# A change to a kernel

A Trainium2 kernel in raw Bass. Each change is traced through the code before it is run; then its result is given, and at the end why.

## The inputs

From the reference program:

~~~python
kernel_name = 'mk_xattn_ffn_d2_seqx_r8_7a8386'
~~~

The reference program's inputs, by name, type and shape:

~~~text
x: float32 [8, 128, 128]
ctx_768: float32 [8, 128, 96]
L0_xattn_Wq: float32 [128, 512]
L0_xattn_Wk: float32 [96, 512]
L0_xattn_Wv: float32 [96, 512]
L0_xattn_Wo: float32 [512, 128]
L0_xattn_bo: float32 [128]
L0_ffn_Wg: float32 [128, 8]
L0_ffn_W1: float32 [8, 128, 256]
L0_ffn_W2: float32 [8, 128, 256]
L0_ffn_W3: float32 [8, 256, 128]
L1_xattn_Wq: float32 [128, 128]
L1_xattn_bq: float32 [128]
L1_xattn_Wk: float32 [96, 128]
L1_xattn_bk: float32 [128]
L1_xattn_Wv: float32 [96, 128]
L1_xattn_bv: float32 [128]
L1_xattn_Wo: float32 [128, 128]
L1_xattn_bo: float32 [128]
L1_ffn_k0: bool [256, 512]
L1_ffn_k1: bool [512, 512]
L1_ffn_k2: bool [512, 128]
L1_ffn_s0: float32 []
L1_ffn_s1: float32 []
L1_ffn_s2: float32 []
~~~

## The kernel

This version passes the check below. Parts that the changes do not touch are left out, as marked.

~~~python
from contextlib import ExitStack
import concourse.bass as bass
from concourse import mybir
F32 = mybir.dt.float32
F32R = mybir.dt.float32r
I32 = mybir.dt.int32
U32 = mybir.dt.uint32
U8 = mybir.dt.uint8
ALU = mybir.AluOpType
ACT = mybir.ActivationFunctionType
X = mybir.AxisListType.X
P = 128
NB = 8
NP = NB // 2
TG = 512
NT = NB * P // TG
C = 128
# ... lines 18 to 21 left out
NC0 = I0 // P
# ... lines 23 to 30 left out
RSQRT_SEED = 0x5F3759DF
def f32(ap):
    return ap.bitcast(F32)
def program(nc, a, out):
    with ExitStack() as ctx:
        def sb(name, shape, dt=F32):
            return ctx.enter_context(nc.sbuf_tensor(name, shape, dt))
        def sem(name):
            return ctx.enter_context(nc.semaphore(name))
        x_sb = sb("x_sb", [P, NB, C])
        ctx_sb = sb("ctx_sb", [P, NB, CK])
        ident = sb("ident", [P, P])
        ones = sb("ones", [P, P])
        zero = sb("zero", [P, 1])
        warm = sb("warm", [P, 1])
        ctxT = sb("ctxT", [CK1, NB * P])
        ctxT_hi = sb("ctxT_hi", [CK1, NB * P], F32R)
        ctxT_lo = sb("ctxT_lo", [CK1, NB * P], F32R)
        stats = sb("stats", [P, NB, 6])
        meanvar = sb("meanvar", [P, NB, 2])
        ve = sb("ve", [P, NB])
# ... lines 52 to 58 stand in the diff
        w_raw = sb("w_raw", [P, 2, I0])
        wq0, wk0, w12 = w_raw[:, 0, :], w_raw[0:CK, 1, :], w_raw
        wq0_hi = sb("wq0_hi", [C, I0], F32R)
        wq0_lo = sb("wq0_lo", [C, I0], F32R)
        wk0_hi = sb("wk0_hi", [CK1, I0], F32R)
        wk0_lo = sb("wk0_lo", [CK1, I0], F32R)
        wv0 = sb("wv0", [CK, I0])
        wo0 = sb("wo0", [P, NC0, C])
        bo0 = sb("bo0", [P, C])
        kT0 = sb("kT0", [P, NC0, NB * P])
        v0 = sb("v0", [P, NB, I0])
        q_z = sb("q_z", [P, 2, NC0, 2 * P])
# ... lines 71 to 107 left out
        ones_r = sb("ones_r", [2, TG], F32R)
        block_of = sb("block_of", [P, 4])
        row_i = sb("row_i", [P, 1], I32)
        bit_i = sb("bit_i", [P, 3], I32)
        is_lo = sb("is_lo", [P, 3])
        sign = sb("sign", [P, 3])
        part = sb("part", [P, 2, TG], F32R)
# ... lines 115 to 122 left out
        k0_i = sb("k0_i", [P, 2, F1 // 4], I32)
        k1_i = sb("k1_i", [P, F1 // P, F2 // 4], I32)
        k2_i = sb("k2_i", [P, F2 // P, C // 4], I32)
# ... lines 126 to 129 left out
        scale = sb("scale", [P, 3])
        scale2 = sb("scale2", [P, 3])
        h_c = sb("h_c", [P, 2, F1 // P, TG], F32R)
# ... lines 133 to 141 left out
        sh1T = probsT[:, :, :, :].rearrange("p j (a h) k -> p (j a) (h k)", a=2)
        h_a = k_bd[:, :, :, :, :].rearrange("p s g h k -> p s g (h k)")
        h_b = k_st[:, :, :].rearrange("p (s g) (u n) -> p s (g u) n", s=2, u=2)
        D_ORDER = ([(0, 0, m) for m in range(4)] + [(1, 0, 0), (1, 0, 1), (1, 0, 2), (0, 1, 0), (0, 1, 1), (0, 1, 2),
                    (0, 1, 3), (1, 0, 3)] + [(1, 1, m) for m in range(4)] + [(2, 0, 0), (2, 1, 0)])
        h_at = {(0, 0): h_a, (0, 1): h_b, (1, 0): h_c, (1, 1): h_a}
        yT = oT[:, :, :]
        fin = o_sb[:, :, :]
# ... lines 150 to 156 stand in the diff
        stored = sem("stored")
        const_ok, zeros_ok, split_w0, split_w1, masks = (sem(n) for n in (
            "const_ok", "zeros_ok", "split_w0", "split_w1", "masks"))
# ... lines 160 to 167 stand in the diff
                                    "oT_ps", "oT", "wo", "x"))
        g_T, g_lT, g_ps, g_lg, g_top, g_idx, g_f, g_d, g_e, g_s, g_w, g_pick, g_sel, g_ok = (
            sem("g_" + n) for n in ("T", "lT", "ps", "lg", "top", "idx", "f", "d", "e", "s", "w", "pick", "sel", "ok"))
        b_hi, b_lo, b_h, b_g, b_silu, b_u, b_y, b_acc = (
            sem("b_" + n) for n in ("hi", "lo", "h", "g", "silu", "u", "y", "acc"))
        k1_ps, k1_part, k1_st, v1_ps, v1_ok = (sem(n) for n in ("k1_ps", "k1_part", "k1_st", "v1_ps", "v1_ok"))
        c_q_ps, c_part, c_q, c_k, c_qs, c_v, c_s, c_max, c_sub, c_exp, c_pt_ps, c_pt, c_o, c_ov, c_ovT, c_rs, c_norm, \
            c_oT_ps, c_oT, c_wo, c_x = (
                sem("c_" + n) for n in ("q_ps", "part", "q", "k", "qs", "v", "s", "max", "sub", "exp", "pt_ps", "pt", "o",
                                        "ov", "ovT", "rs", "norm", "oT_ps", "oT", "wo", "x"))
        d_w, d_ps, d_relu_a, d_relu_v, d_yT, d_hi, d_lo, d_lo_p, d_y, d_yT_ps, d_x = (
            sem("d_" + n) for n in ("w", "ps", "relu_a", "relu_v", "yT", "hi", "lo", "lo_p", "y", "yT_ps", "x"))
# ... lines 180 to 192 left out
        def _(sp):
            sp.dma_start(ctx_sb[:, :, :], A["ctx_768"].rearrange("b t c -> t b c")).then_inc(ld_ctx, 16)
            sp.dma_start(wv0[:, :], A["L0_xattn_Wv"]).then_inc(ld_v0, 16)
            sp.dma_start(x_sb[:, :, :], A["x"].rearrange("b t c -> t b c")).then_inc(ld_x, 16)
# ... lines 197 to 205 left out
            for dst, src in ((k0_i[:, :, :], A["L1_ffn_k0"].rearrange("(k p) c -> p k c", p=P)),
                             (k1_i[:, :, :], A["L1_ffn_k1"].rearrange("(k p) c -> p k c", p=P)),
                             (k2_i[:, :, :], A["L1_ffn_k2"].rearrange("(k p) c -> p k c", p=P)),
                             (scale[:, 0:1], row(A["L1_ffn_s0"], P)), (scale[:, 1:2], row(A["L1_ffn_s1"], P)),
                             (scale[:, 2:3], row(A["L1_ffn_s2"], P))):
# ... lines 211 to 226 left out
            for t in range(NT):
                sp.wait_ge(d_x, t + 1)
                sp.dma_start(out[t * 4:t * 4 + 4].rearrange("b t c -> t b c"),
                             fin[:, t, :].rearrange("p (b c) -> p b c", c=C)).then_inc(stored, 16)
            sp.wait_ge(stored, 16 * NT)
        @block.gpsimd
        def _(pool):
            step = [0]
            def chain(ins):
# ... lines 236 to 241 stand in the diff
            pool.affine_select(out=ident[:, :], in_=ident[:, :], compare_op=ALU.not_equal, fill=1.0, base=0,
                               pattern=[[-1, P]], channel_multiplier=1).then_inc(const_ok, 1)
            pool.wait_ge(const_ok, 2)
            pool.memset(ctxT[CK:CK1, :], 1.0).then_inc(const_ok, 1)
            pool.wait_ge(const_ok, 3)
            pool.memset(q_z[:, :, :, :], 0.0).then_inc(zeros_ok, 1)
            chain(pool.iota(iota_e[:, :, :], [[0, NB], [1, E]], base=0, channel_multiplier=0,
                            allow_small_or_imprecise_dtypes=True))
            pool.iota(row_i[:, :], [[0, 1]], base=0, channel_multiplier=1).then_inc(const_ok, 1)
            pool.wait_ge(ld_w0, 16 * 5)
            for w, hi, lo in ((wk0, wk0_hi, wk0_lo), (wq0, wq0_hi, wq0_lo)):
                rows = w.shape[0]
                chain(pool.tensor_copy(hi[0:rows, :], w))
                pool.tensor_tensor(lo[0:rows, :], w, f32(hi[0:rows, :]), ALU.subtract).then_inc(split_w0, 1)
            pool.wait_ge(ld_x, 16)
            for b in range(NB):
                pool.wait_ge(ln_xn, b + 1)
                pool.tensor_tensor(x_sb[:, b, :], x_sb[:, b, :], bo0[:, :], ALU.add).then_inc(xb0, 1)
            pool.wait_ge(ld_w1, 16 * 8)
            def split_repeated(w, hi, lo):
                chain(pool.tensor_copy(stacked(hi), repeated(w)))
                pool.tensor_tensor(stacked(lo), repeated(w), stacked(f32(hi)), ALU.subtract).then_inc(split_w1, 1)
            pool.wait_ge(k0_ps, NC0 * NT)
            split_repeated(wk1, wk1_hi, wk1_lo)
            pool.memset(f32(ones_r[:, :]), 1.0).then_inc(split_w1, 1)
            chain(pool.memset(block_of[:, :], 1.0))
            chain(pool.affine_select(out=block_of[:, :], in_=block_of[:, :], compare_op=ALU.is_ge, fill=0.0, base=0,
                                     pattern=[[-32, 4]], channel_multiplier=1))
            chain(pool.affine_select(out=block_of[:, :], in_=block_of[:, :], compare_op=ALU.is_ge, fill=0.0, base=31,
                                     pattern=[[32, 4]], channel_multiplier=-1))
            def split_expert(e, buf):
                pool.wait_ge(ld_up[buf], (e - buf) * 16 + 32)
                if not isinstance(e, int) or e >= 2:
                    pool.wait_ge(b_g, e * 4 - 4)
                pool.tensor_tensor(w12_hi[:, buf, :], w12[:, buf, :], zero[:, :].to_broadcast([P, 2 * HID]),
                                   ALU.add).then_inc(b_hi, 1)
                pool.wait_ge(b_hi, e + 1)
                pool.tensor_tensor(w12_lo[:, buf, :], w12[:, buf, :], f32(w12_hi[:, buf, :]), ALU.subtract).then_inc(b_lo, 1)
            split_expert(0, 0)
            split_expert(1, 1)
            pool.wait_ge(ld_d, 16 * 6)
            pool.tensor_scalar(d1_w[:, :, :], k1_u[:, :, :], 2.0, -1.0, ALU.mult, ALU.add).then_inc(d_w, 1)
# ... lines 284 to 289 stand in the diff
            for j in range(2):
                pool.wait_ge(zeros_ok, 2 + j)
                for half in range(2):
                    pool.memset(diagonal(j, half, 64), 1.0).then_inc(zeros_ok, 1)
            with pool.Fori(1, E // 2) as i:
                for buf in range(2):
                    split_expert(i * 2 + buf, buf)
            def stage_k(b, j):
                keys = f32(k_st[:, :, bass.ds(b * P, P)]).unsqueeze(2).to_broadcast([P, NG, 4, P])
                blocks = block_of[:, :].unsqueeze(1).unsqueeze(3).to_broadcast([P, NG, 4, P])
                pool.tensor_tensor(k_bd[:, j, :, :, :], keys, blocks, ALU.mult).then_inc(c_k, 1)
            def stage_q(b, j):
                pool.tensor_copy(q_st[:, j, :, :], f32(q_all[:, :, bass.ds(b * P, P)])).then_inc(c_qs, 1)
            def stage_v(b, j):
                for half in range(2):
                    src = v1[:, bass.ds(b, 1), 64 * half:64 * half + 64].rearrange("p o (h d) -> p (o h) d", d=D1)
                    pool.tensor_copy(diagonal(j, half, 0), src).then_inc(c_v, 1)
            pool.wait_ge(zeros_ok, 7)
            pool.wait_ge(v1_ok, NT)
            pool.wait_ge(k1_st, 2)
            for j in range(2):
# ... lines 311 to 316 stand in the diff
                pool.wait_ge(c_s, p * 8 - 4)
                pool.wait_ge(k1_st, NK1)
                stage_k(p * 2, 0)
                pool.wait_ge(c_q, NG * NT)
                stage_q(p * 2, 0)
                pool.wait_ge(c_o, p * 8 - 4)
                stage_v(p * 2, 0)
                pool.wait_ge(c_s, p * 8)
                stage_k(p * 2 + 1, 1)
# ... lines 326 to 331 stand in the diff
                pool.wait_ge(d_relu_a, n // 2 + 1)
                h = h_at[layer, t]
                pool.tensor_tensor(h[:, 1, m, :], relu[:, n % 4, :], f32(h[:, 0, m, :]), ALU.subtract).then_inc(d_lo_p, 1)
        @block.tensor
        def _(pe):
            def split3(dst, w_hi, w_lo, x_hi, x_lo, start=True, stop=True):
                pe.matmul(dst, w_hi, x_hi, start=start, stop=False)
                pe.matmul(dst, w_hi, x_lo, start=False, stop=False)
                return pe.matmul(dst, w_lo, x_hi, start=False, stop=stop)
            def ln_transposes(s, t):
                for k in range(4):
                    pe.wait_ge(ln_xn, NB * s + 4 * t + k + 1)
                    ins = pe.transpose(ps[:, LN_BANK[s][t], k * P:(k + 1) * P], xn[:, 4 * t + k, :], ident[:, :])
                ins.then_inc(ln_ps, 1)
# ... lines 346 to 355 left out
            for b in range(NB):
                pe.wait_ge(ctxT_f, b // 4 + 1)
                if b >= 2:
                    pe.wait_ge(v0_ok, b - 1)
                pe.matmul(ps[:, 4 + b % 2, :], ctxT[0:CK, b * P:(b + 1) * P], wv0[:, :],
                          start=True, stop=True).then_inc(v0_ps, 1)
            def k0_keys(t, k, bank):
                sl = slice(t * TG, (t + 1) * TG)
                split3(ps[:, bank, :], wk0_hi[0:CK, k * P:(k + 1) * P], wk0_lo[0:CK, k * P:(k + 1) * P],
                       ctxT_hi[0:CK, sl], ctxT_lo[0:CK, sl]).then_inc(k0_ps, 1)
            pe.wait_ge(split_w0, 1)
            pe.wait_ge(ctxT_ok, 1)
            for k in range(NC0):
# ... lines 369 to 375 stand in the diff
                for m in range(2):
                    for k in (2 * m, 2 * m + 1):
                        ins = split3(ps[:, M0 + m, (k % 2) * 2 * P:(k % 2 + 1) * 2 * P],
                                     wq0_hi[:, k * P:(k + 1) * P], wq0_lo[:, k * P:(k + 1) * P],
                                     xT_hi[:, bass.ds(p * 2 * P, 2 * P)], xT_lo[:, bass.ds(p * 2 * P, 2 * P)])
# ... lines 381 to 386 stand in the diff
                ins.then_inc(a_s, 1)
            def a_probs_turn(p, j):
                pe.wait_ge(a_exp, p * 2 + j + 1)
                if j == 1:
                    pe.wait_ge(a_pt_v, p * 3 + 2)
                elif isinstance(p, int) and p == 0:
                    pe.wait_ge(k0_ok_v, 4)
                for h in range(H0):
# ... lines 395 to 405 left out
            def a_out_turn(p, j):
                if isinstance(p, int) and p == NP - 1:
                    pe.wait_ge(v1_ok, 1)
                pe.wait_ge(a_norm, p * 2 + j + 1)
                for k in range(NC0):
                    ins = pe.transpose(ps[:, M0 + j, k * P:(k + 1) * P], o_sb[:, j, k * P:(k + 1) * P], ident[:, :])
                ins.then_inc(a_oT_ps, 1)
            def a_out(p, j):
                pe.wait_ge(a_oT, p * 2 + j + 1)
                for k in range(NC0):
                    ins = pe.matmul(ps[:, M0 + j, 0:C], oT[:, j, k * P:(k + 1) * P], wo0[:, k, :],
                                    start=(k == 0), stop=(k == NC0 - 1))
                ins.then_inc(a_wo, 1)
            def a_step(p, first, last):
                a_probs_turn(p, 0)
                if not last:
# ... lines 422 to 426 left out
                else:
                    pe.wait_ge(a_x, p * 2)
                    for b in range(NB):
                        ins = pe.matmul(ps[:, M0 if b < 4 else 1, (b % 4) * C:(b % 4 + 1) * C],
                                        ctxT[:, b * P:(b + 1) * P], wv1[:, :], start=True, stop=True)
# ... lines 432 to 436 left out
                if not last:
                    pe.wait_ge(a_qe, p * 2 + 4)
                    pe.wait_ge(a_qo, p * 2 + 4)
                    pe.wait_ge(a_norm, p * 2 + 1)
                    a_scores(p + 1, 0)
                a_out_turn(p, 0)
                a_out_turn(p, 1)
                if last:
                    ln_transposes(1, 0)
                else:
# ... lines 447 to 462 stand in the diff
            k0_keys(1, 2, M0)
            k0_keys(1, 3, M0 + 1)
            pe.wait_ge(v0_ok, NB)
            a_step(0, True, False)
            with pe.Fori(1, NP - 1) as p:
                a_step(p, False, False)
            a_step(NP - 1, False, True)
            def k1_keys(i, m):
                for k in range(2):
                    gs, cols = slice((2 * m + k) * P, (2 * m + k + 1) * P), bass.ds(i * 2 * P, 2 * P)
                    ins = split3(ps[:, M0 + m, k * 2 * P:(k + 1) * 2 * P], wk1_hi[:, gs], wk1_lo[:, gs],
                                 ctxT_hi[:, cols], ctxT_lo[:, cols])
                ins.then_inc(k1_ps, 1)
            pe.wait_ge(masks, 12)
            def gate_logits(t):
                split3(ps[0:E, M0 if t == 0 else 4, :], wg_hi[:, :], wg_lo[:, :],
                       xT_hi[:, t * TG:(t + 1) * TG], xT_lo[:, t * TG:(t + 1) * TG]).then_inc(g_T, 1)
            def b_hidden(q, buf, t, chunks=range(NH)):
                for c in chunks:
                    v = q * NH + c
                    if not (isinstance(q, int) and q == 0):
                        pe.wait_ge(b_u, v - 1)
                    sl = slice(t * TG, (t + 1) * TG)
                    for half, bank, s in ((0, c, b_h), (HID, 2 + c, b_g)):
                        w = slice(half + c * P, half + (c + 1) * P)
                        split3(ps[:, bank, :], w12_hi[:, buf, w], w12_lo[:, buf, w],
                               xT_hi[:, sl], xT_lo[:, sl]).then_inc(s, 1)
# ... lines 490 to 497 left out
            pe.wait_ge(ln_lo, 2 + 1)
            pe.wait_ge(b_lo, 1)
            pe.wait_ge(v1_ok, NT)
# ... lines 501 to 503 left out
            pe.wait_ge(ln_lo, 2 * NT)
            gate_logits(1)
            b_hidden(1, 0, 1, (0,))
            pe.wait_ge(g_lT, NT)
# ... lines 508 to 536 left out
            def c_queries(n):
                g, t = n % NG, n // NG
                bank = g if t == 0 else M0 + 1
                pe.wait_ge(ln_lo, 2 * NT + t + 1)
                pe.wait_ge(ln_hi, 2 * NT + t + 1)
                if n > NG:
                    pe.wait_ge(c_q, n)
                gs, sl = slice(g * P, (g + 1) * P), slice(t * TG, (t + 1) * TG)
                split3(ps[:, bank, :], wq1_hi[:, gs], wq1_lo[:, gs], xT_hi[:, sl], xT_lo[:, sl], stop=False)
                pe.matmul(ps[:, bank, :], bq1_s[:, gs], ones_r[:, :], start=False, stop=True).then_inc(c_q_ps, 1)
            def c_scores(p, u):
# ... lines 548 to 551 left out
                if isinstance(n, int) and n < 8:
# ... lines 553 to 559 left out
                if not (isinstance(p, int) and n < 4):
# ... lines 561 to 568 left out
            def c_values(p, u, first):
                j, half = u // 4, u % 4 // 2
                pe.wait_ge(c_pt, p * 8 + (u + 1))
                if u % 4 == 0:
                    pe.wait_ge(c_v, p * 4 + (2 * j + 2))
                    if not (first and isinstance(p, int)):
                        pe.wait_ge(c_x, p * 2 + (j - 1))
                    elif j == 1:
                        pe.wait_ge(c_q, NG * NT)
                for h in range(4):
                    hh = 4 * (u % 4) + h
                    ins = pe.matmul(ps[:, M0 + j, half * P:(half + 1) * P], v_bd[j][:, hh, :],
                                    sh1T[:, u % 4, h * P:(h + 1) * P], start=(hh % 8 == 0), stop=(hh % 8 == 7))
                ins.then_inc(c_o, 1)
            def c_tail(b, j, stage):
                if stage == 0:
                    pe.wait_ge(c_ov, b + 1)
                    for half in range(2):
                        ins = pe.transpose(ps[:, M0 + j, (2 + half) * P:(3 + half) * P], ov[:, half * P:(half + 1) * P],
                                           ident[:, :])
                    ins.then_inc(c_ovT, 1)
                elif stage == 1:
                    pe.wait_ge(c_norm, b + 1)
                    pe.transpose(ps[:, M0 + j, 0:P], o1[:, :], ident[:, :]).then_inc(c_oT_ps, 1)
                else:
                    pe.wait_ge(c_oT, b + 1)
                    pe.matmul(ps[:, M0 + j, P:P + C], o1T[:, :], wo1[:, :], start=True, stop=True).then_inc(c_wo, 1)
            def d_unit(n):
                layer, t, m = D_ORDER[n]
                sl, ms = slice(t * TG, (t + 1) * TG), slice(m * P, (m + 1) * P)
                if n == 0:
                    pe.wait_ge(d_w, 3)
                if layer == 0:
                    pe.wait_ge(ln_lo, 3 * NT + t + 1)
                    pe.wait_ge(ln_hi, 3 * NT + t + 1)
                    terms = [(d0_w[:, ms], xx[:, sl]) for xx in (xT_hi, xT_lo)]
# ... lines 605 to 616 left out
            def c_step(p, first, last):
                for u in range(8):
                    if first and u < 4:
                        c_queries(NG + u)
                    if not (last and u + 3 >= 8):
                        c_scores(p, u + 3)
                    if not (last and u == 7):
# ... lines 624 to 629 left out
                    if last and u == 4:
                        ln_transposes(3, 0)
                    if last and u >= 6:
# ... lines 633 to 650 left out
                    ln_transposes(3, 1)
                d_unit(n)
            for t in range(NT):
                pe.wait_ge(d_yT, t + 1)
                for k in range(4):
                    ins = pe.transpose(ps[:, 4 + t, k * P:(k + 1) * P], yT[:, t, k * P:(k + 1) * P], ident[:, :])
                ins.then_inc(d_yT_ps, 1)
        @block.scalar
# ... lines 659 to 669 stand in the diff
                act.activation(xT_hi[:, sl], ps[:, LN_BANK[s][t], :], ACT.Copy).then_inc(ln_hi, 1)
            for t in range(NT):
                act.wait_ge(ctxT_ps, t + 1)
# ... lines 673 to 684 stand in the diff
                act.activation(kT0[:, k, 0:TG], ps[:, k, :], ACT.Copy).then_inc(k0_ok_a, 1)
            ln_hi_copy(0, 1)
            def a_query_copy(n):
                act.wait_ge(zeros_ok, 1)
                for m in range(2):
                    act.wait_ge(a_q_ps, n + m + 1)
                    act.activation(q_od[64:P, 2 * m:2 * m + 2, :],
                                   ps[64:P, M0 + m, :].rearrange("p (k t) -> p k t", k=2), ACT.Copy,
                                   scale=D0 ** -0.5).then_inc(a_qo, 1)
            def a_exp_heads(p, j):
                act.wait_ge(a_max, p * 2 + j + 1)
                for h in range(H0):
                    ins = act.activation(probs[:, j, h, :], ps[:, 2 * j + h // 4, (h % 4) * P:(h % 4 + 1) * P], ACT.Exp,
                                         bias=negmax[:, j, h:h + 1], scale=1.0, accum_out=sums[:, j, h:h + 1])
                ins.then_inc(a_exp, 1)
            def a_oT_copy(p, j):
                act.wait_ge(a_oT_ps, p * 2 + j + 1)
                act.activation(oT[:, j, :], ps[:, M0 + j, :], ACT.Copy).then_inc(a_oT, 1)
            def a_step(p, last):
                a_exp_heads(p, 1)
                if not last:
                    a_query_copy(p * 2 + 2)
                act.wait_ge(a_pt_ps, p * 2 + 2)
                act.activation(probsT[:, 1, 4:8, :].rearrange("p h k -> p (h k)"), ps[:, 5, :], ACT.Copy).then_inc(a_pt_a, 1)
                if last:
                    for k in range(NT):
# ... lines 711 to 713 left out
                        act.activation(v1[:, 4 * k:4 * k + 4, :], ps[:, 1 if k else M0, :].rearrange("p (b c) -> p b c", c=C),
                                       ACT.Copy).then_inc(v1_ok, 1)
                a_oT_copy(p, 0)
                a_oT_copy(p, 1)
                if last:
# ... lines 719 to 727 left out
            def b_silu_step(q):
                for c in range(NH):
                    v = q * NH + c
                    act.wait_ge(b_h, v + 1)
                    if not (isinstance(q, int) and q == 0):
                        act.wait_ge(b_u, v - 1)
                    act.activation(silu[:, c, :], ps[:, c, :], ACT.Silu).then_inc(b_silu, 1)
            def k1_signed(i, m):
                act.wait_ge(k1_ps, i * 2 + (m + 1) if not isinstance(i, int) else NK1 - m)
                act.activation(part[:, m, :], ps[:, M0 + m, :], ACT.Copy, scale=sign[:, 1:2]).then_inc(k1_part, 1)
            def gate_copy(t):
# ... lines 739 to 745 stand in the diff
            b_silu_step(1)
            act.wait_ge(g_d, 1)
            act.activation(gw[:, 1, :], gd[:, :], ACT.Sigmoid).then_inc(g_w, 1)
            table(ACT.Silu)
            act.wait_ge(masks, 12)
            with act.Fori(0, NP - 1) as i:
                k1_signed(i, 0)
                b_silu_step(i * 4 + 2)
# ... lines 754 to 762 left out
            def c_query_signed(n):
                act.wait_ge(c_q_ps, n + 1)
                if n >= 2:
                    act.wait_ge(c_q, n - 1)
                else:
                    act.wait_ge(k1_st, NK1 - n)
                act.activation(part[:, n % 2, :], ps[:, n if n < NG else M0 + 1, :], ACT.Copy,
                               scale=sign[:, 0:1]).then_inc(c_part, 1)
# ... lines 771 to 777 stand in the diff
                act.activation(sh1[:, u % 4, :], sh1[:, u % 4, :], ACT.Exp, scale=D1 ** -0.5).then_inc(c_exp, 1)
            def c_turn_copy(p, u):
                act.wait_ge(c_pt_ps, p * 8 + (u + 1))
                act.activation(sh1T[:, u % 4, :], ps[:, 4 + u % 2, :], ACT.Copy).then_inc(c_pt, 1)
            def c_tail(b, j, stage):
                if stage == 0:
                    act.wait_ge(c_o, b * 4 + 4)
                    act.activation(ov[:, :], ps[:, M0 + j, 0:2 * P], ACT.Copy).then_inc(c_ov, 1)
                elif stage == 2:
                    act.wait_ge(c_oT_ps, b + 1)
                    act.activation(o1T[:, :], ps[:, M0 + j, 0:P], ACT.Copy).then_inc(c_oT, 1)
            def c_step(p, first, last):
                for u in range(8):
# ... lines 791 to 796 left out
                    if not (last and u + 2 >= 8):
                        c_exp_unit(p, u + 2)
                    if not (last and u == 7):
                        c_turn_copy(p, u + 1)
                    if last and u == 4:
                        ln_hi_copy(3, 0)
            def d_evacuate(n):
# ... lines 804 to 807 left out
                act.activation(h_at[layer, t][:, 0, m, :], ps[:, (n + 1) % 4, :], ACT.Relu,
                               scale=scale2[:, layer:layer + 1]).then_inc(d_hi, 1)
                if n % 2 == 0:
                    if n >= 8:
                        act.wait_ge(d_lo, n - 5)
                    act.activation(relu[:, n % 4, :], ps[:, (n + 1) % 4, :], ACT.Relu,
                                   scale=scale2[:, layer:layer + 1]).then_inc(d_relu_a, 1)
            c_exp_unit(0, 0)
            c_exp_unit(0, 1)
            c_turn_copy(0, 0)
            c_step(0, True, False)
            with act.Fori(1, NP - 1) as p:
                c_step(p, False, False)
            c_step(NP - 1, False, True)
            d_evacuate(0)
            c_tail(NB - 1, 1, 0)
# ... lines 824 to 831 stand in the diff
            for t in range(NT):
                act.wait_ge(d_ps, 16 + t + 1)
                act.activation(yT[:, t, :], ps[:, 1 + t, :], ACT.Copy, scale=scale[:, 2:3]).then_inc(d_yT, 1)
        @block.vector
        def _(dve):
            nwt = [0]
            def ln_stats(b):
                dve.bn_stats(stats[:, b:b + 1, :].rearrange("p o s -> p (o s)") if isinstance(b, int) else
                             stats[:, bass.ds(b, 1), :].rearrange("p o s -> p (o s)"),
                             x_sb[:, b, :] if isinstance(b, int) else
                             x_sb[:, bass.ds(b, 1), :].rearrange("p o c -> p (o c)")).then_inc(ln_st, 1)
            def newton(ins):
# ... lines 844 to 872 stand in the diff
                                      ALU.subtract, ALU.mult).then_inc(ln_xn, 1)
            def ln_low(s, t):
                dve.wait_ge(ln_hi, NT * s + t + 1)
                sl = slice(t * TG, (t + 1) * TG)
                dve.tensor_tensor(xT_lo[:, sl], ps[:, LN_BANK[s][t], :], f32(xT_hi[:, sl]), ALU.subtract).then_inc(ln_lo, 1)
            dve.wait_ge(ld_x, 16)
            for b in range(NB):
                ln_stats(b)
            ln_root(0, 0)
            ln_scale(0)
            for t in range(NT):
                dve.wait_ge(ctxT_h, t + 1)
                sl = slice(t * TG, (t + 1) * TG)
                dve.tensor_tensor(ctxT_lo[:, sl], ctxT[:, sl], f32(ctxT_hi[:, sl]), ALU.subtract).then_inc(ctxT_ok, 1)
            ln_root(0, 1)
            ln_scale(1)
            def k0_copy(t, k, bank):
                dve.wait_ge(k0_ps, NC0 * t + k + 1)
                dve.tensor_copy(kT0[:, k, t * TG:(t + 1) * TG], ps[:, bank, :]).then_inc(k0_ok_v, 1)
# ... lines 892 to 898 stand in the diff
                dve.tensor_scalar(scale2[:, :], scale[:, :], 2.0, None, ALU.mult).then_inc(masks, 1)
                dve.wait_ge(masks, 1)
                dve.tensor_scalar(scale2[:, 0:1], scale2[:, 0:1], 2.0, None, ALU.mult).then_inc(masks, 1)
                dve.wait_ge(ld_w0, 16 * 5)
                dve.tensor_copy(wg_hi[:, :], wg[:, :]).then_inc(masks, 1)
                dve.wait_ge(masks, 3)
                dve.tensor_tensor(wg_lo[:, :], wg[:, :], f32(wg_hi[:, :]), ALU.subtract).then_inc(masks, 1)
            def stack_masks():
# ... lines 907 to 913 left out
                dve.tensor_scalar(sign[:, :], is_lo[:, :], -2.0, 1.0, ALU.mult, ALU.add).then_inc(masks, 1)
                dve.wait_ge(masks, 9)
                dve.wait_ge(ld_w1, 16 * 8)
                dve.tensor_scalar(bq1_r[:, :], bq1[:, :], sign[0:2, 2:3], None, ALU.mult).then_inc(masks, 1)
                dve.wait_ge(masks, 10)
                dve.scalar_tensor_tensor(bq1_p[:, :], bq1[:, :], is_lo[0:2, 2:3], f32(bq1_r[:, :]), ALU.mult, ALU.add).then_inc(masks, 1)
                dve.wait_ge(masks, 11)
                dve.tensor_copy(stacked(bq1_s), repeated(bq1_p)).then_inc(masks, 1)
            def a_query_copy(n):
                for m in range(2):
                    dve.wait_ge(a_q_ps, n + m + 1)
                    dve.tensor_scalar(q_ev[0:64, 2 * m:2 * m + 2, :],
                                      ps[0:64, M0 + m, :].rearrange("p (k t) -> p k t", k=2), D0 ** -0.5, None,
                                      ALU.mult).then_inc(a_qe, 1)
# ... lines 928 to 936 left out
            def a_normalise(p, j):
# ... lines 938 to 941 left out
                dve.tensor_tensor(o_sb[:, j, :].rearrange("p (h d) -> p h d", d=D0),
                                  ps[:, 2 * j, :].rearrange("p (h d) -> p h d", d=D0),
                                  rsum[:, j, :].unsqueeze(2).to_broadcast([P, H0, D0]), ALU.mult).then_inc(a_norm, 1)
            def a_residual(p, j):
                dve.wait_ge(a_wo, p * 2 + j + 1)
                xs = x_sb[:, bass.ds(p * 2 + j, 1), :].rearrange("p o c -> p (o c)")
                dve.tensor_tensor(xs, ps[:, M0 + j, 0:C], xs, ALU.add).then_inc(a_x, 1)
            def a_step(p, first, last):
                a_probsT_copy(p, 0)
                if first:
                    stack_masks()
                else:
                    for j in range(2):
                        dve.wait_ge(a_x, p * 2 + (j - 1))
                        ln_stats(p * 2 + (j - 2))
                if not last:
# ... lines 958 to 976 stand in the diff
            k0_copy(1, 1, 5)
            a_rowmax(0, 1)
            k0_copy(1, 2, M0)
            k0_copy(1, 3, M0 + 1)
            dve.wait_ge(xb0, NB)
            a_step(0, True, False)
            with dve.Fori(1, NP - 1) as p:
                a_step(p, False, False)
            a_step(NP - 1, False, True)
            for b in (NB - 2, NB - 1):
# ... lines 987 to 992 stand in the diff
                    v = q * NH + c
                    dve.wait_ge(b_silu, v + 1)
                    dve.wait_ge(b_g, v + 1)
                    dve.tensor_tensor(uT[:, slot, c, :], ps[:, 2 + c, :], silu[:, c, :], ALU.mult).then_inc(b_u, 1)
            def b_add(q, slot, e, t, before):
                dve.wait_ge(b_y, q + 1)
                dve.wait_ge(b_acc, before)
                for k in range(4):
                    b = 4 * t + k
                    ins = dve.scalar_tensor_tensor(x_sb[:, b, :], ps[:, 4 + slot, k * C:(k + 1) * C],
                                                   comb[:, bass.ds(e, 1), b:b + 1].rearrange("p o b -> p (o b)"),
                                                   x_sb[:, b, :], ALU.mult, ALU.add)
                ins.then_inc(b_acc, 1)
            def k1_stack(i, m):
                dve.wait_ge(k1_part, i * 2 + (m + 1) if not isinstance(i, int) else NK1 - m)
                dve.scalar_tensor_tensor(k_st[:, 2 * m:2 * m + 2, bass.ds(i * 2 * P, 2 * P)],
                                         ps[:, M0 + m, :].rearrange("p (g n) -> p g n", g=2), is_lo[:, 1:2],
                                         f32(part[:, m, :]).rearrange("p (g n) -> p g n", g=2),
                                         ALU.mult, ALU.add).then_inc(k1_st, 1)
# ... lines 1012 to 1021 left out
            dve.tensor_tensor(gd[:, :], top[:, :, 1], top[:, :, 0], ALU.subtract).then_inc(g_d, 1)
# ... lines 1023 to 1026 left out
            dve.tensor_scalar(gw[:, 0, :], gw[:, 1, :], -1.0, 1.0, ALU.mult, ALU.add).then_inc(g_w, 1)
# ... lines 1028 to 1032 left out
            for k in range(2):
                dve.wait_ge(g_pick, k + 1)
                dve.tensor_tensor(picked[:, k, :, :], pick[:, k, :, :], gw[:, k, :].unsqueeze(2).to_broadcast([P, NB, E]),
                                  ALU.mult).then_inc(g_sel, 1)
            dve.wait_ge(g_sel, 2)
            for t in range(NT):
                bs = slice(4 * t, 4 * t + 4)
                dve.tensor_tensor(comb[:, :, bs].rearrange("p e b -> p b e"), picked[:, 0, bs, :], picked[:, 1, bs, :],
                                  ALU.add).then_inc(b_acc, 1)
# ... lines 1042 to 1063 left out
            ln_root(2, 0)
            ln_scale(0)
            b_add(q + 3, 1, E - 1, 1, q + 4)
            ln_low(2, 0)
            k1_stack(NP - 1, 0)
            dve.wait_ge(b_acc, q + 6)
            for b in range(4, NB):
                ln_stats(b)
            def c_query_stack(n):
                g, t = n % NG, n // NG
# ... lines 1074 to 1080 stand in the diff
                n = p * 8 + u
                dve.wait_ge(c_s, n + 1)
                src = ps[:, u % 4, :].rearrange("p (h k) -> p h k", k=P)
                dve.tensor_reduce(negmax1[:, u % 4, :], src, X, ALU.max, negate=True).then_inc(c_max, 1)
                if not (isinstance(p, int) and n < 4):
                    dve.wait_ge(c_pt_ps, n - 3)
                dve.wait_ge(c_max, n + 1)
                dve.tensor_tensor(sh1[:, u % 4, :].rearrange("p (h k) -> p h k", k=P), src,
                                  negmax1[:, u % 4, :].unsqueeze(2).to_broadcast([P, 4, P]), ALU.add).then_inc(c_sub, 1)
            def c_tail(b, j, stage):
                if stage == 1:
                    dve.wait_ge(c_ovT, b + 1)
                    o = ps[:, M0 + j, 2 * P:4 * P].rearrange("p (a s h d) -> p a s h d", a=2, s=2, d=D1)
                    dve.reciprocal(rsum1[:, :].rearrange("p (a h) -> p a h", a=2), o[:, :, 1, :, 0]).then_inc(c_rs, 1)
                    dve.wait_ge(c_rs, b + 1)
                    dve.tensor_tensor(o1[:, :].rearrange("p (a h d) -> p a h d", a=2, d=D1), o[:, :, 0, :, :],
                                      rsum1[:, :].rearrange("p (a h) -> p a h", a=2).unsqueeze(3)
                                      .to_broadcast([P, 2, 8, D1]), ALU.mult).then_inc(c_norm, 1)
                elif stage == 3:
                    dve.wait_ge(c_wo, b + 1)
                    xs = x_sb[:, bass.ds(b, 1), :].rearrange("p o c -> p (o c)")
                    dve.tensor_tensor(xs, ps[:, M0 + j, P:P + C], xs, ALU.add).then_inc(c_x, 1)
                    dve.wait_ge(c_x, b + 1)
                    ln_stats(b)
            def c_step(p, first, last):
                for u in range(8):
                    if u < 4 and not first:
                        c_tail(p * 2 - 1, 1, u)
                    if first and u < 4:
                        c_query_stack(NG + u)
                    if u >= 4:
# ... lines 1112 to 1123 stand in the diff
            ln_low(2, 1)
            c_shift(0, 1)
            c_shift(0, 2)
            dve.wait_ge(xb1, NB)
            c_step(0, True, False)
            with dve.Fori(1, NP - 1) as p:
                c_step(p, False, False)
            c_step(NP - 1, False, True)
            def d_whole(n):
# ... lines 1133 to 1136 left out
                dve.tensor_scalar(relu[:, n % 4, :], ps[:, (n + 1) % 4, :], scale2[:, layer:layer + 1], 0.0,
                                  ALU.mult, ALU.max).then_inc(d_relu_v, 1)
            def d_low(n):
                layer, t, m = D_ORDER[n]
                h = h_at[layer, t]
                dve.wait_ge(d_hi, n + 1)
                dve.wait_ge(d_relu_a if n % 2 == 0 else d_relu_v, n // 2 + 1)
                dve.tensor_tensor(h[:, 1, m, :], relu[:, n % 4, :], f32(h[:, 0, m, :]), ALU.subtract).then_inc(d_lo, 1)
            c_tail(NB - 1, 1, 1)
            d_whole(1)
            c_tail(NB - 1, 1, 3)
            d_low(1)
# ... lines 1149 to 1154 stand in the diff
                if n % 2 == 1:
                    d_whole(n)
                d_low(n)
            for t in range(NT):
                dve.wait_ge(d_yT_ps, t + 1)
                dve.tensor_tensor(fin[:, t, :], ps[:, 4 + t, :],
                                  x_sb[:, 4 * t:4 * t + 4, :].rearrange("p b c -> p (b c)"), ALU.add).then_inc(d_x, 1)
_INS = ['x', 'ctx_768', 'L0_xattn_Wq', 'L0_xattn_Wk', 'L0_xattn_Wv', 'L0_xattn_Wo', 'L0_xattn_bo', 'L0_ffn_Wg',
# ... lines 1163 to 1184 left out
~~~

## The check

Each version is built for the chip and then run in the instruction-level simulator with its race detector on. The run must end, and the outputs must be finite and agree with the reference within bounds. A version can fail by a data race, a semaphore race, a deadlock, NaN or inf, wrong values, a read of memory that it has not written, or a refusal by the build. The simulator fills memory that was never written with NaN and refuses most reads of bytes that still belong to an earlier tile.

## Change 1, to the kernel above

~~~diff
--- before.py
+++ after.py
@@ -52,7 +52,6 @@
         rs = sb("rs", [P, NB])
         nt = sb("nt", [P, NB])
         nu = sb("nu", [P, NB])
-        nm = sb("nm", [P, NB])
         xn = sb("xn", [P, NB, C])
         xT_hi = sb("xT_hi", [P, NB * P], F32R)
         xT_lo = sb("xT_lo", [P, NB * P], F32R)
@@ -150,7 +149,7 @@
         ps = ctx.enter_context(nc.psum_tensor("ps", [P, 8, 512], F32))
         M0 = 6
         NK1 = 2 * NP
-        LN_BANK = ((M0, M0 + 1), (4, M0 + 1), (3, M0 + 1), (0, M0 + 1))
+        LN_BANK = ((M0, 5), (4, M0 + 1), (3, M0 + 1), (0, M0 + 1))
         ld_x, ld_ctx, ld_v0, ld_w0, ld_w1, ld_d = (sem(n) for n in ("ld_x", "ld_ctx", "ld_v0", "ld_w0", "ld_w1", "ld_d"))
         ld_up = [sem("ld_up0"), sem("ld_up1")]
         ld_down = [sem("ld_down0"), sem("ld_down1")]
@@ -160,8 +159,8 @@
         pool_step = sem("pool_step")
         ctxT_ps, ctxT_f, ctxT_h, ctxT_ok = (sem(n) for n in ("ctxT_ps", "ctxT_f", "ctxT_h", "ctxT_ok"))
         k0_ps, k0_ok_a, k0_ok_v, v0_ps, v0_ok = (sem(n) for n in ("k0_ps", "k0_ok_a", "k0_ok_v", "v0_ps", "v0_ok"))
-        ln_st, ln_mv, ln_nw, ln_nm, ln_xn, ln_ps, ln_hi, ln_lo = (sem(n) for n in (
-            "ln_st", "ln_mv", "ln_nw", "ln_nm", "ln_xn", "ln_ps", "ln_hi", "ln_lo"))
+        ln_st, ln_mv, ln_nw, ln_seed, ln_rs, ln_xn, ln_ps, ln_hi, ln_lo = (sem(n) for n in (
+            "ln_st", "ln_mv", "ln_nw", "ln_seed", "ln_rs", "ln_xn", "ln_ps", "ln_hi", "ln_lo"))
         xb0, xb1 = sem("xb0"), sem("xb1")
         a_q_ps, a_qe, a_qo, a_s, a_max, a_exp, a_pt_ps, a_pt_v, a_pt_a, a_o, a_rs, a_norm, a_oT_ps, a_oT, a_wo, a_x = (
             sem("a_" + n) for n in ("q_ps", "qe", "qo", "s", "max", "exp", "pt_ps", "pt_v", "pt_a", "o", "rs", "norm",
@@ -236,6 +235,25 @@
                 step[0] += 1
                 ins.then_inc(pool_step, 1)
                 pool.wait_ge(pool_step, step[0])
+            def ln_root(s, t):
+                pool.wait_ge(ln_seed, s)
+                bs = slice(4 * t, 4 * t + 4)
+                v, y, h, z = ve[:, bs], rs[:, bs], nt[:, bs], nu[:, bs]
+                chain(pool.tensor_tensor(h, y, y, ALU.mult))
+                chain(pool.tensor_tensor(h, h, v, ALU.mult))
+                chain(pool.tensor_scalar(z, h, -10.0 / 3, None, ALU.add))
+                chain(pool.tensor_tensor(z, z, h, ALU.mult))
+                chain(pool.tensor_scalar(z, z, 5.0, None, ALU.add))
+                chain(pool.tensor_tensor(y, z, y, ALU.mult))
+                chain(pool.tensor_tensor(h, y, y, ALU.mult))
+                chain(pool.tensor_tensor(h, h, v, ALU.mult))
+                chain(pool.tensor_scalar(h, h, -0.5 * 0.375 ** 3, 1.5 * 0.375, ALU.mult, ALU.add))
+                pool.tensor_tensor(y, h, y, ALU.mult).then_inc(ln_rs, 1)
+            def ln_scale(s, t):
+                pool.wait_ge(ln_rs, s)
+                for b in range(4 * t, 4 * t + 4):
+                    pool.tensor_scalar(xn[:, b, :], x_sb[:, b, :], meanvar[:, b, 0:1], rs[:, b:b + 1],
+                                       ALU.subtract, ALU.mult).then_inc(ln_xn, 1)
             pool.memset(ones[:, :], 1.0).then_inc(const_ok, 1)
             chain(pool.memset(ident[:, :], 0.0))
             chain(pool.memset(zero[:, :], 0.0))
@@ -284,6 +302,7 @@
             pool.tensor_scalar(d2_w[:, :, :], k2_u[:, :, :], 2.0, -1.0, ALU.mult, ALU.add).then_inc(d_w, 1)
             pool.wait_ge(a_q_ps, 2 * NP)
             split_repeated(wq1, wq1_hi, wq1_lo)
+            ln_root(1, 0)
             pool.wait_ge(a_wo, NB)
             for j in range(2):
                 pool.memset(v_bd[j], 0.0).then_inc(zeros_ok, 1)
@@ -311,6 +330,9 @@
                 stage_k(j, j)
                 stage_v(j, j)
             for b in range(NB):
+                if b == 4:
+                    ln_root(2, 1)
+                    ln_scale(2, 1)
                 pool.wait_ge(ln_xn, 2 * NB + b + 1)
                 pool.tensor_tensor(x_sb[:, b, :], x_sb[:, b, :], bo1[:, :], ALU.add).then_inc(xb1, 1)
             with pool.Fori(1, NP) as p:
@@ -326,6 +348,8 @@
                 stage_q(p * 2 + 1, 1)
                 pool.wait_ge(c_o, p * 8)
                 stage_v(p * 2 + 1, 1)
+            ln_root(3, 0)
+            ln_scale(3, 0)
             for n in (0, 2):
                 layer, t, m = D_ORDER[n]
                 pool.wait_ge(d_hi, n + 1)
@@ -369,7 +393,8 @@
                 k0_keys(0, k, k)
                 if k == 0:
                     ln_transposes(0, 0)
-                if k == NC0 - 1:
+                if k == 2:
+                    pe.wait_ge(v0_ok, NB)
                     ln_transposes(0, 1)
             pe.wait_ge(split_w0, 2)
             def a_queries(p):
@@ -381,6 +406,9 @@
                     ins.then_inc(a_q_ps, 1)
             def a_scores(p, j):
                 for h in range(H0):
+                    if isinstance(p, int) and p == 0 and j == 0 and h % 4 == 0:
+                        pe.wait_ge(a_qe, h // 4 + 1)
+                        pe.wait_ge(a_qo, h // 4 + 1)
                     q = (q_ev if h % 2 == 0 else q_od)[:, h // 2, j * P:(j + 1) * P]
                     ins = pe.matmul(ps[:, 2 * j + h // 4, (h % 4) * P:(h % 4 + 1) * P], q,
                                     kT0[:, h // 2, bass.ds(p * 2 * P + j * P, P)], start=True, stop=True)
@@ -447,16 +475,16 @@
                     a_scores(p + 1, 1)
                 a_out(p, 0)
                 a_out(p, 1)
-            pe.wait_ge(ln_lo, NT)
-            pe.wait_ge(ln_hi, NT)
+            pe.wait_ge(ln_lo, 1)
+            pe.wait_ge(ln_hi, 1)
             a_queries(0)
-            pe.wait_ge(a_qe, 2)
-            pe.wait_ge(a_qo, 2)
             pe.wait_ge(k0_ok_a, 2)
             pe.wait_ge(k0_ok_v, 2)
             pe.wait_ge(zeros_ok, 1)
             a_scores(0, 0)
             pe.wait_ge(ctxT_ok, NT)
+            pe.wait_ge(ln_lo, NT)
+            pe.wait_ge(ln_hi, NT)
             k0_keys(1, 0, 4)
             k0_keys(1, 1, 5)
             a_scores(0, 1)
@@ -659,11 +687,6 @@
         def _(act):
             def table(function):
                 act.activation(warm[:, :], zero[:, :], function)
-            def ln_scale(s):
-                act.wait_ge(ln_nm, s)
-                for b in range(4, NB):
-                    act.activation(xn[:, b, :], x_sb[:, b, :], ACT.Identity, bias=nm[:, b:b + 1],
-                                   scale=rs[:, b:b + 1]).then_inc(ln_xn, 1)
             def ln_hi_copy(s, t):
                 act.wait_ge(ln_ps, NT * s + t + 1)
                 sl = slice(t * TG, (t + 1) * TG)
@@ -673,12 +696,12 @@
                 act.activation(ctxT[0:CK, t * TG:(t + 1) * TG], ps[0:CK, t, :], ACT.Copy).then_inc(ctxT_f, 1)
             act.wait_ge(const_ok, 3)
             act.wait_ge(ctxT_f, NT)
-            for t in range(NT):
-                sl = slice(t * TG, (t + 1) * TG)
-                act.activation(ctxT_hi[:, sl], ctxT[:, sl], ACT.Copy).then_inc(ctxT_h, 1)
             for b in range(NB):
                 act.wait_ge(v0_ps, b + 1)
                 act.activation(v0[:, b, :], ps[:, 4 + b % 2, :], ACT.Copy).then_inc(v0_ok, 1)
+                if b < NT:
+                    sl = slice(b * TG, (b + 1) * TG)
+                    act.activation(ctxT_hi[:, sl], ctxT[:, sl], ACT.Copy).then_inc(ctxT_h, 1)
             ln_hi_copy(0, 0)
             for k in (0, 2):
                 act.wait_ge(k0_ps, k + 1)
@@ -739,7 +762,6 @@
                 act.wait_ge(g_T, t + 1)
                 act.activation(lgT[:, t * TG:(t + 1) * TG], ps[0:E, M0 if t == 0 else 4, :], ACT.Copy).then_inc(g_lT, 1)
             b_silu_step(0)
-            ln_scale(1)
             ln_hi_copy(1, 1)
             gate_copy(0)
             gate_copy(1)
@@ -771,7 +793,6 @@
             ln_hi_copy(2, 0)
             for n in range(NG):
                 c_query_signed(n)
-            ln_scale(2)
             ln_hi_copy(2, 1)
             def c_exp_unit(p, u):
                 act.wait_ge(c_sub, p * 8 + (u + 1))
@@ -824,8 +845,6 @@
             d_evacuate(1)
             c_tail(NB - 1, 1, 2)
             for n in range(2, 16):
-                if n == 4:
-                    ln_scale(3)
                 if n == 5:
                     ln_hi_copy(3, 1)
                 d_evacuate(n)
@@ -844,29 +863,30 @@
                 nwt[0] += 1
                 ins.then_inc(ln_nw, 1)
                 dve.wait_ge(ln_nw, nwt[0])
-            def ln_guess(s, t):
-                bs = slice(4 * t, 4 * t + 4)
+            def ln_moments(s, t):
                 for b in range(4 * t, 4 * t + 4):
                     dve.wait_ge(ln_st, NB * s + b + 1)
                     dve.bn_aggr(meanvar[:, b, :], stats[:, b, :]).then_inc(ln_mv, 1)
+            def ln_guess(s, t):
+                bs = slice(4 * t, 4 * t + 4)
+                ln_moments(s, t)
                 dve.wait_ge(ln_mv, NB * s + 4 * t + 4)
                 newton(dve.tensor_scalar(ve[:, bs], meanvar[:, bs, 1], EPS, None, ALU.add))
                 newton(dve.tensor_scalar(nt[:, bs].bitcast(I32), ve[:, bs].bitcast(I32), 1, None, ALU.logical_shift_right))
-                newton(dve.tensor_scalar(rs[:, bs].bitcast(I32), nt[:, bs].bitcast(I32), -1.0, float(RSQRT_SEED), ALU.mult, ALU.add))
+                ins = dve.tensor_scalar(rs[:, bs].bitcast(I32), nt[:, bs].bitcast(I32), -1.0, float(RSQRT_SEED), ALU.mult, ALU.add)
+                return ins
+            def ln_seed_pool(s, t):
+                ln_guess(s, t).then_inc(ln_seed, 1)
+            def ln_root(s, t):
+                bs = slice(4 * t, 4 * t + 4)
+                newton(ln_guess(s, t))
                 newton(dve.tensor_tensor(nt[:, bs], rs[:, bs], rs[:, bs], ALU.mult))
                 newton(dve.tensor_tensor(nu[:, bs], nt[:, bs], ve[:, bs], ALU.mult))
-            def ln_refine(s, t):
-                bs = slice(4 * t, 4 * t + 4)
                 newton(dve.scalar_tensor_tensor(nt[:, bs], nu[:, bs], -10.0 / 3, nu[:, bs], ALU.add, ALU.mult))
                 newton(dve.scalar_tensor_tensor(rs[:, bs], nt[:, bs], 5.0, rs[:, bs], ALU.add, ALU.mult))
                 newton(dve.tensor_tensor(nt[:, bs], rs[:, bs], rs[:, bs], ALU.mult))
                 newton(dve.scalar_tensor_tensor(nu[:, bs], nt[:, bs], -0.5 * 0.375 ** 3, ve[:, bs], ALU.mult, ALU.mult))
                 newton(dve.scalar_tensor_tensor(rs[:, bs], nu[:, bs], 1.5 * 0.375, rs[:, bs], ALU.add, ALU.mult))
-                if s > 0 and t == 1:
-                    dve.scalar_tensor_tensor(nm[:, bs], meanvar[:, bs, 0], -1.0, rs[:, bs], ALU.mult, ALU.mult).then_inc(ln_nm, 1)
-            def ln_root(s, t):
-                ln_guess(s, t)
-                ln_refine(s, t)
             def ln_scale(t):
                 for b in range(4 * t, 4 * t + 4):
                     dve.tensor_scalar(xn[:, b, :], x_sb[:, b, :], meanvar[:, b, 0:1], rs[:, b:b + 1],
@@ -892,7 +912,6 @@
             ln_low(0, 0)
             k0_copy(0, 1, 1)
             k0_copy(0, 3, 3)
-            ln_low(0, 1)
             def small_weights():
                 dve.wait_ge(ld_d, 16 * 6)
                 dve.tensor_tensor(d0_w[:, :], k0_u[:, 0, :], k0_u[:, 1, :], ALU.subtract).then_inc(d_w, 1)
@@ -958,19 +977,21 @@
                     a_query_copy(p * 2 + 2)
                 a_probsT_copy(p, 1)
                 if last:
-                    ln_root(1, 0)
+                    ln_seed_pool(1, 0)
                 a_normalise(p, 0)
                 a_normalise(p, 1)
                 if not last:
                     a_rowmax(p + 1, 0)
                     a_rowmax(p + 1, 1)
                 else:
+                    dve.wait_ge(ln_rs, 1)
                     ln_scale(0)
                 a_residual(p, 0)
                 if last:
                     ln_low(1, 0)
                 a_residual(p, 1)
             a_query_copy(0)
+            ln_low(0, 1)
             small_weights()
             a_rowmax(0, 0)
             k0_copy(1, 0, 4)
@@ -987,6 +1008,7 @@
                 dve.wait_ge(a_x, b + 1)
                 ln_stats(b)
             ln_root(1, 1)
+            ln_scale(1)
             ln_low(1, 1)
             def b_gate(q, slot):
                 for c in range(NH):
@@ -1074,7 +1096,7 @@
                 dve.wait_ge(c_part, n + 1)
                 dve.scalar_tensor_tensor(q_all[:, g, t * TG:(t + 1) * TG], ps[:, g if t == 0 else M0 + 1, :],
                                          is_lo[:, 0:1], f32(part[:, n % 2, :]), ALU.mult, ALU.add).then_inc(c_q, 1)
-            ln_root(2, 1)
+            ln_seed_pool(2, 1)
             for n in range(NG):
                 c_query_stack(n)
             def c_shift(p, u):
@@ -1112,12 +1134,8 @@
                         c_tail(p * 2, 0, u - 4)
                     if not (last and u + 3 >= 8):
                         c_shift(p, u + 3)
-                    if last and u == 1:
-                        ln_guess(3, 0)
-                    if last and u == 2:
-                        ln_refine(3, 0)
-                    if last and u == 3:
-                        ln_scale(0)
+                    if last and u == 0:
+                        ln_seed_pool(3, 0)
                     if last and u == 4:
                         ln_low(3, 0)
             c_shift(0, 0)
@@ -1149,6 +1167,7 @@
             d_whole(3)
             d_low(3)
             ln_root(3, 1)
+            ln_scale(1)
             for n in range(4, 16):
                 if n == 5:
                     ln_low(3, 1)
~~~

### Trace

1. The hunks in order.
   - `nm` is dropped.
   - `LN_BANK[0]` becomes (6, 5).
   - `ln_nm` gives way to `ln_seed` and `ln_rs`.
   - Pool gains `ln_root` and `ln_scale`, called for (1,0) root only, (2,1) and (3,0).
   - PE moves the (0,1) transposes to k == 2 behind `v0_ok` NB. `a_scores(0,0)` waits `a_qe`/`a_qo` per half, and the `ln_lo`/`ln_hi` waits are split into 1 and NT.
   - ACT loses `ln_scale`, and the `ctxT_hi` copies move into the v0 loop.
   - DVE splits moments, guess and root, gains `ln_seed_pool`, moves `ln_low(0,1)` after `a_query_copy(0)`, and calls `ln_scale(1)` itself for s = 1 and 3.

2. Bank 5 at the start. V0 matmuls use `4 + b % 2`, so ACT reads bank 5 up to b = 7. `pe.wait_ge(v0_ok, NB)` stands directly before `ln_transposes(0, 1)`, so those reads have completed. ACT reads bank 5 in `ln_hi_copy(0, 1)`; DVE's `ln_low` waits `ln_hi` 2, so the two readers do not overlap. The next PE writer is `k0_keys(1, 1, 5)`, behind `ln_lo` NT and `ln_hi` NT. Bank 5 is ordered.

3. Do `a_queries(0)` start too early with waits of 1? They write banks 6 and 7 and read columns 0..255 of `xT_hi`/`xT_lo`, all in t = 0. Bank 6 was last read by `ln_low(0,0)`, which is `ln_lo` = 1. Bank 7 no longer serves the first LN, and no earlier printed use of it exists. Columns of t = 1 are needed only from p = 2, after the NT waits.

4. `a_scores(0,0)` with h // 4 = 0 waits for copy m = 0, which fills chunks 0 and 1; heads 0..3 use `h // 2` = 0, 1. At h = 4 it waits for 2, covering chunks 2 and 3. Later `k0_keys(1, 2, M0)` and the M0+1 one overwrite banks 6 and 7 after both copies were observed there. Calls with p + 1 = 1 skip the new waits, and `a_step` keeps its own for those.

5. Could the start deadlock? ACT's v0 loop puts `ctxT_h` after v0 copies 0 and 1. PE's v0 matmul b waits `v0_ok` b − 1 and `ctxT_f`, never `ctxT_ok`, so v0 runs through. DVE reaches `ln_root(0,1)` after both `ctxT_h`, so `ln_xn` reaches 8 and PE continues past k == 2 to k = 3, which DVE's `k0_copy(0, 3, 3)` needs. DVE then does `a_query_copy(0)`, then `ln_low(0,1)`; PE waits `ln_lo` NT only after `a_scores(0,0)`. No cycle. The ACT read of `ctxT` still follows `ctxT_f` NT and `const_ok` 3.

6. Seed counts. DVE calls `ln_seed_pool` for (1,0), (2,1), (3,0), giving 1, 2, 3; Pool waits s = 1, 2, 3. `ln_rs` is incremented by Pool alone, 1, 2, 3, and DVE waits 1. `ln_nw` counts only ops passed to `newton`, and `nwt` moves with them; no call lies in a `Fori`. The seed op itself increments `ln_seed`, so Pool's overwrite of `nt` follows its read. Pool's ops are each chained, and `ln_scale` waits `ln_rs`, so no stale read on Pool.

7. Pool arithmetic: z = (h − 10/3)·h + 5, y = z·y, then h = y²v, h·c + 1.5·0.375, y = h·y. DVE computes the same polynomial. `(x - mean) * rs` equals the old Identity form. All operands are SBUF fp32, with two fp32 pointer scalars, so no PSUM rule is touched.

8. `ln_xn` now has increments from two engines. Does a wait meet a mix? s = 1: DVE both. s = 2: DVE makes 17..20, and Pool makes 21..24 only after its own b = 3 wait for 20. s = 3: Pool makes 25..28. DVE's `ln_scale(1)` comes after `ln_low(3, 0)`, which needs `ln_hi`, which needs the transposes that waited 28. Every count has one possible source.

9. Pool placement. For (1,0), Pool reaches it after `a_q_ps` 8, issued by the next-to-last PE step; DVE's wait on `ln_rs` is in the last step. Stats 0..3 were issued by then. For (2,1), Pool needs `ln_xn` 20 from `ln_scale(0)`, and the seed follows on DVE before any wait on Pool. For (3,0), Pool's loop ends at p = 3 with `c_o` 24, met by units before the last step's, so Pool is free before PE's u == 4 transposes. Stats 0..3 belong to earlier tails. No cycle.

10. Shared data. `ln_scale(2, 1)` reads `x_sb` 4..7 before the additions of `bo1`, which wait 2·NB + b + 1; DVE's stats precede the seed. At s = 3, `x_sb` 0..3 are final once `c_x` was waited for. Roots use disjoint columns 0..3 and 4..7, so DVE's other root does not meet Pool's.

11. The removed ACT scaling carried order. At (2,1), ACT had waited `k1_st`; now Pool's `ln_xn` lets PE write bank 7. Its earlier readers are `k1_signed(…, 1)` and `k1_stack(…, 1)`. The final `k1_stack(NP - 1, 0)` waits `k1_part` 8, so the m = 1 one (NK1 − 1) goes before it, and the seed comes after both on DVE. The Trainium skill's VectorE page says the next op does not start until the pipe empties, and the PSUM page calls VectorE's queue strict FIFO. The reads are over before the seed.

12. The (3,0) transposes write bank 0. The old `ln_scale(0)` came at u == 3, after `c_shift(3, 4)`, the last reader of bank 0; the new seed comes at u == 0, after only `c_shift(3, 3)`. Does `ln_xn` still protect bank 0? It does not. But PE's probability turn for unit 4 precedes the u == 4 transposes, since `c_values(3, 4)`'s `c_pt` chain needs it, and that turn consumes `sh1` after `c_exp`, which waits `c_sub` of unit 4. Both reads of bank 0 lie before that `c_sub`. The turn's own wait is in left-out lines, but its data dependence must be met in the passing code.

13. (1,1) and (3,1) on bank 7: DVE scales after `a_x` NB and after `c_x` of b = 7. ACT's bank 7 reads (`oT`, `o1T`) were waited for by PE itself. `ln_hi_copy(1, 1)` waits `ln_ps`, whose `ln_xn` now depends on DVE alone, so no new loop forms. `xn` rows rewritten were last transposed one LN earlier, a phase that DVE or Pool has observed.

14. Weighing: no fault stands. The riskiest new access is the earlier release of bank 0 for LN 3, closed by `act.wait_ge(c_sub, …)` ahead of the turn; next is bank 7 at (2,1), closed by DVE's order. The forecast is a pass, with residual doubt from left-out PE lines.

Verdict before the run: it passes the check (chance of passing: 85 in 100).

### Result

The version passed the check.

## Why change 1 passed

A near version failed with a data race:

~~~text
PsumBankConflict: PSUM bank conflict (core 0): Activation READ(ps) and the earlier PE WRITE(ps) both use PSUM bank 7, partitions 0-31, and nothing orders them: the earlier instruction is PE instruction #56 and engine Activation is only synchronized with PE instructions through #41.
Prior Instruction I-491 :  PE Matmult out=[dt.float32@ps_set+3840:[[4096, 128], [1, 256]]] in=[dt.float32r@xT_hi_set:[[1024, 128], [1, 256]], dt.float32r@wq0_lo_set+384:[[512, 128], [1, 128]]] start_tensor_calc=False stop_tensor_calc=True tile_size=(128, 128) tile_position=(0, 0)  update:S[a_q_ps]++1
[cut]
~~~

From that version to this one:

~~~diff
--- before.py
+++ after.py
@@ -150,5 +150,5 @@
         M0 = 6
         NK1 = 2 * NP
-        LN_BANK = ((M0, M0 + 1), (4, M0 + 1), (3, M0 + 1), (0, M0 + 1))
+        LN_BANK = ((M0, 5), (4, M0 + 1), (3, M0 + 1), (0, M0 + 1))
         ld_x, ld_ctx, ld_v0, ld_w0, ld_w1, ld_d = (sem(n) for n in ("ld_x", "ld_ctx", "ld_v0", "ld_w0", "ld_w1", "ld_d"))
         ld_up = [sem("ld_up0"), sem("ld_up1")]
@@ -395,4 +395,5 @@
                     ln_transposes(0, 0)
                 if k == 2:
+                    pe.wait_ge(v0_ok, NB)
                     ln_transposes(0, 1)
             pe.wait_ge(split_w0, 2)
~~~

The easiest break is the early start of `a_queries(0)`. It writes PSUM banks 6 and 7 after waiting only for `ln_lo` 1 and `ln_hi` 1, which cover `t = 0`. In the kernel before the change, the waits for `NT` stood there and kept those writes behind both evacuations of the first layer norm.

The near version kept `LN_BANK[0]` at `(M0, M0 + 1)`. Its second half therefore still stood in bank 7, and nothing ordered its read by ACT before the queries' write, which in the message came first. The message names a PE matmul at offset 3840 = 7·512 + 256, updating `a_q_ps`: the second half of `m = 1`. The Activation read is likely `ln_hi_copy(0, 1)`, since the message names partitions 0-31 and `a_query_copy` on ACT starts at partition 64.

`LN_BANK = ((M0, 5), ...` moves that half out of the queries' way. Bank 5 still holds V0 products, so `pe.wait_ge(v0_ok, NB)` must precede `ln_transposes(0, 1)`; the move without that wait was not run. The `NT` waits now stand before `k0_keys(1, 1, 5)`, the next writer of bank 5.

The rule comes from the PSUM skill page and the message: two engines' accesses to one bank and quadrant must be ordered. The simulator's pass is not a chip run.

The trace in hindsight. The forecast was right. Steps 2 and 3 decided it: "Bank 7 no longer serves the first LN" is exactly what the near version lacked, and the `v0_ok` wait closes the new use of bank 5. Step 12 rested on the unit 4 turn, whose lines and waits are left out. Step 11 took the order of the `k1_stack` calls partly from left-out lines, and cited the pipe-drain sentence without the VectorE page's qualification that an op not held starts earlier; strict FIFO was its other support. The pass settles the doubts about banks 0 and 7 in the simulator only.

To carry over. When a wait covering both halves of a result is weakened to the first half so that PE can start sooner, check which PSUM bank the second half still occupies, and, if it is moved, who last read its new bank.
